# A change to a kernel

A Trainium2 kernel in raw Bass. Each change is traced through the code before it is run; then its result is given, and at the end why.

## The inputs

From the reference program:

~~~python
kernel_name = 'mk_lm_tower_d1_tok_ids512_r4_312ec1'
~~~

The reference program's inputs, by name, type and shape:

~~~text
x: int32 [128, 128]
L0_tok_pos_table: float32 [512, 128]
L0_tok_nest_table: float32 [16, 128]
L0_tok_seg_table: float32 [8, 128]
L0_tok_W: float32 [384, 128]
L0_attn_wq: float32 [128, 8, 64]
L0_attn_bq: float32 [8, 64]
L0_attn_wk: float32 [128, 8, 64]
L0_attn_bk: float32 [8, 64]
L0_attn_wv: float32 [128, 8, 64]
L0_attn_bv: float32 [8, 64]
L0_attn_wo: float32 [8, 64, 128]
L0_attn_bo: float32 [128]
L0_ffn_router_w: float32 [8, 128]
L0_ffn_router_b: float32 [8]
L0_ffn_fc1_w: float32 [8, 512, 128]
L0_ffn_fc1_b: float32 [8, 512]
L0_ffn_fc2_w: float32 [8, 128, 256]
L0_ffn_fc2_b: float32 [8, 128]
~~~

## The kernel

This version passes the check below. Parts that the changes do not touch are left out, as marked.

~~~python
import numpy as np
import concourse.bass as bass
from concourse import mybir
from concourse.alu_op_type import AluOpType as ALU
from contextlib import ExitStack
S = 128
D = 128
HEADS, HD = 8, 64
PAIRS = HEADS // 2
NEST, SEG = 16, 8
PARTS = 3
CODES = PARTS * (NEST + SEG)
EXPERTS, HID = 8, 256
FC1 = 2 * HID
GB = 4
OB = 2 * GB
NEG_INF = -10000000000.0
HUGE = 3.0e38
EPS = 1e-5
# ... lines 20 to 27 stand in the diff
    for k in range(OB):
        half, n = k // GB, k % GB
# ... lines 30 to 35 stand in the diff
        steps.append(("value", half + 1, n))
        late("mix", k - 1)
        steps.append(("exp", k, 0))
        steps.append(("key", half + 1, n))
        if n == 0:
            late("route_ranks", g - 1)
        elif n == 1:
            late("route_norm", g)
            steps.append(("onehot", half + 2))
        elif n == 2:
            late("route_normT", g)
        elif n == 3:
            late("route_logits", g)
        late("mixT", k - 1)
        steps.append(("exp", k, 1))
        if n == 0:
            late("route_rows", g - 1)
            late("scatter", g - 1, 0)
        elif n == 1:
            steps.append(("embed", half + 2))
            steps.append(("residual", half + 1))
            late("route_weight", g - 1)
            late("route_scale", g)
        elif n == 2:
            steps.append(("norm", half + 2))
            late("scatter", g - 1, 1)
# ... lines 62 to 71 stand in the diff
def build(nc, a, out, hmid, codes_dram, xs, ys, spare, nseq):
    F32, F32R, BF16, I32 = mybir.dt.float32, mybir.dt.float32r, mybir.dt.bfloat16, mybir.dt.int32
# ... lines 74 to 76 left out
    octets = nseq // OB
    chunks = 4 if nseq == 128 else 2
    per_chunk = octets // chunks
# ... lines 80 to 85 stand in the diff
            return ctx.enter_context(nc.sbuf_tensor(name, shape, dt))
        def sem(name):
            return ctx.enter_context(nc.semaphore(name))
        led = []
        def led_sem(name):
            s = sem(name)
            led.append(s)
            return s
        ident = sb("ident", [128, 128])
# ... lines 95 to 115 left out
        xT_hi = [sb(f"xT_hi{i}", [D, GB * S], F32R) for i in range(2)]
        xT_lo = [sb(f"xT_lo{i}", [D, GB * S], F32R) for i in range(2)]
# ... lines 118 to 121 left out
        def scratch(room, parts, cols, dt=F32):
            at = taken[room]
# ... lines 124 to 137 left out
        masked = [sb(f"masked{i}", [S, HEADS, S]) for i in range(2)]
        neg_max = [sb(f"neg_max{i}", [S, HEADS]) for i in range(2)]
        probs = [sb(f"probs{i}", [S, HEADS, S]) for i in range(2)]
        sums = [sb(f"sums{i}", [S, HEADS]) for i in range(2)]
        inv_sums = sb("inv_sums", [S, HEADS])
        probsT = sb("probsT", [S, HEADS, S])
# ... lines 144 to 147 left out
        earlier = sb("earlier", [128, 128], BF16)
        ones = sb("ones", [128, 128], BF16)
# ... lines 150 to 163 left out
        rows_all = sb("rows_all", [S, 2, per_chunk * OB], I32)
        weights_all = sb("weights_all", [S, 2, per_chunk * OB])
        ends = sb("ends", [1, EXPERTS], I32)
        tile_no = sb("tile_no", [1, TILES]); tiles_f = sb("tiles_f", [1, EXPERTS]); tiles_i = sb("tiles_i", [1, EXPERTS], I32)
        tiles_end = sb("tiles_end", [1, EXPERTS]); passed = masked[0][0:1].rearrange("p a b -> p (a b)")[:, 0:TILES * EXPERTS].rearrange("p (t e) -> p t e", e=EXPERTS)
        tab = sb("tab", [1, 4, TILES]); tile_row = sb("tile_row", [1, TILES], I32); tile_expert = sb("tile_expert", [1, TILES], I32)
        zeros = sb("zeros", [S, D])
        w1_hi = sb("w1_hi", [D, EXPERTS * FC1], F32R); w1_lo = sb("w1_lo", [D, EXPERTS * FC1], F32R)
        w1_raw = [kT[1], qT[1]]
# ... lines 173 to 185 stand in the diff
        s_codes_out = sem("s_codes_out"); s_pool = sem("s_pool"); s_dve = sem("s_dve"); s_table_ps = sem("s_table_ps")
        s_table = sem("s_table"); s_whi = sem("s_whi"); s_wlo = sem("s_wlo"); s_out = sem("s_out")
        codes_in = [led_sem("codes_in0"), led_sem("codes_in1")]
        onehot_ready = led_sem("onehot_ready"); embed_full = led_sem("embed_full"); embedded = led_sem("embedded")
        moments_ready = led_sem("moments_ready"); normed_ready = led_sem("normed_ready"); normT_full = led_sem("normT_full")
        xhi_ready = led_sem("xhi_ready"); xlo_ready = led_sem("xlo_ready")
        qk_full = led_sem("qk_full"); qk_ready = led_sem("qk_ready"); v_full = led_sem("v_full"); v_ready = led_sem("v_ready")
        scores_full = led_sem("scores_full"); masked_ready = led_sem("masked_ready"); max_ready = led_sem("max_ready")
        probs_ready = led_sem("probs_ready"); pTa_full = led_sem("pTa_full"); pTb_full = led_sem("pTb_full")
        pTa_ready = led_sem("pTa_ready"); pTb_ready = led_sem("pTb_ready"); mix_full = led_sem("mix_full")
        mixed_ready = led_sem("mixed_ready"); mixT_full = led_sem("mixT_full"); mixT_ready = led_sem("mixT_ready")
        project_full = led_sem("project_full"); h2_ready = led_sem("h2_ready")
        h2_stored = [led_sem("h2_stored0"), led_sem("h2_stored1")]
        var_ready = led_sem("var_ready"); var2_ready = led_sem("var2_ready"); rstd_ready = led_sem("rstd_ready"); rstd2_ready = led_sem("rstd2_ready")
        bn_done = led_sem("bn_done"); inv_ready = led_sem("inv_ready"); h2_part = led_sem("h2_part")
        p_own = sem("p_own")
        residual_ready = led_sem("residual_ready")
        bn2_done = led_sem("bn2_done"); moments2_ready = led_sem("moments2_ready"); normed2_ready = led_sem("normed2_ready")
        x2T_full = led_sem("x2T_full"); x2T_ready = led_sem("x2T_ready"); logits_full = led_sem("logits_full")
        logits_ready = led_sem("logits_ready"); top_ready = led_sem("top_ready"); top_at_ready = led_sem("top_at_ready")
        top_no_ready = led_sem("top_no_ready"); gap_ready = led_sem("gap_ready"); chosen_ready = led_sem("chosen_ready")
        picked_ready = led_sem("picked_ready"); gap_exp_ready = led_sem("gap_exp_ready")
        gap_one_ready = led_sem("gap_one_ready"); weight0_ready = led_sem("weight0_ready"); weight1_ready = led_sem("weight1_ready")
        weights_kept = led_sem("weights_kept"); ranks_full = led_sem("ranks_full"); ranks_ready = led_sem("ranks_ready")
        filled_step = led_sem("filled_step"); rows_a = led_sem("rows_a"); rows_b = led_sem("rows_b"); rows_c = led_sem("rows_c")
        row_ready = led_sem("row_ready"); rows_kept = led_sem("rows_kept"); filled_next = led_sem("filled_next")
# ... lines 212 to 242 stand in the diff
                sp.sem_inc(s, LEAD)
            sp.dma_start(x_raw[:], a["x"]).then_inc(s_x, 16)
# ... lines 245 to 264 left out
            for n in range(EXPERTS):
                sp.dma_start(xs[EXPERTS * R + n * S:EXPERTS * R + (n + 1) * S], zeros[:]).then_inc(s_trash, 16)
            sp.wait_ge(s_trash, 16 * EXPERTS)
            sp.wait_ge(s_bparts, 1)
            for n in range(PARTS):
                sp.dma_start(b1_parts[n:n + 1].rearrange("p (e n) -> p e n", e=EXPERTS), b_parts[n * EXPERTS:(n + 1) * EXPERTS, 0:FC1]).then_inc(s_bmoved, 16)
                sp.dma_start(b2_parts[n:n + 1].rearrange("p (e n) -> p e n", e=EXPERTS), b_parts[n * EXPERTS:(n + 1) * EXPERTS, FC1:]).then_inc(s_bmoved, 16)
# ... lines 272 to 274 left out
            sp.dma_start(cd[nseq:nseq + OB], codes_sb[0:OB]).then_inc(s_codes_out, 16)
            sp.wait_ge(s_codes_out, 32)
            def load_codes(G, par):
# ... lines 278 to 285 stand in the diff
                        load_codes(2 * o + 3, 1)
                    if st[0] == "route_norm":
                        G = 2 * o + st[1]
                        sp.wait_ge(h2_ready, LEAD + GB * (G + 1))
                        sp.dma_start(hview[G], h2[st[1] % 2][:]).then_inc(h2_stored[st[1] % 2], 16)
            def pad(c):
                sp.wait_ge(ends_ready, LEAD + c + 1)
                carry_wait(sp)
                for e in range(EXPERTS):
                    end = sp.value_load(ends[0:1, e:e + 1], min_val=0, max_val=EXPERTS * R - S)
                    sp.dma_start(xs[bass.ds(end, S)], zeros[:]).then_inc(padded, 16)
# ... lines 297 to 344 stand in the diff
            def link(ins):
                own[0] += 1
# ... lines 347 to 368 left out
            def step(o, st):
# ... lines 370 to 408 left out
                elif kind == "route_rows":
                    G, par = 2 * o + i, i % 2
                    pool.wait_ge(row_ready, LEAD + G + 1)
                    carry_wait(pool)
                    pool.tensor_copy(rows_all[:, :, bass.ds(place(o, i), GB)], row[par][:]).then_inc(rows_kept, 1)
                elif kind == "scatter":
                    par, k = i % 2, st[2]
                    for j in range(GB):
                        pool.indirect_dma_start(xs, bass.IndirectOffsetOnAxis(ap=row[par][:, k, j:j + 1].bitcast(U32), axis=0),
                                                normed2[par][:, j], None).then_inc(scattered[par], 16)
                elif kind == "route_weight":
                    G = 2 * o + i
                    pool.wait_ge(weight1_ready, LEAD + G + 1)
                    carry_wait(pool)
                    pool.tensor_copy(weights_all[:, :, bass.ds(place(o, i), GB)], weight[:]).then_inc(weights_kept, 1)
# ... lines 424 to 473 stand in the diff
            for n in range(EXPERTS):
                act.dma_start(ys[n * R:(n + 1) * R].rearrange("(p r) d -> p r d", p=S),
                              zeros[:].unsqueeze(1).broadcast_to([S, R // S, D])).then_inc(s_yzero, 16)
            act.dma_start(ys[EXPERTS * R:].rearrange("(p r) d -> p r d", p=S),
# ... lines 478 to 480 left out
            nc.scalar.copy(w_hi[:], w_raw[:]).then_inc(s_whi, 1)
            act.wait_ge(s_whi, 2)
            act.wait_ge(s_w1, 16 * 5)
            for n in range(2):
# ... lines 485 to 509 stand in the diff
                    G, par = 2 * o + i, i % 2
                    act.wait_ge(normT_full, LEAD + G + 1)
                    act.wait_ge(v_full, LEAD + GB * (G - 1))
                    act.wait_ge(qk_full, LEAD + 2 * PAIRS * (G - 1))
                    nc.scalar.copy(xT_hi[par][:], ps[:, ROT]).then_inc(xhi_ready, 1)
                elif kind in ("query", "key"):
                    G, par, pair = 2 * o + i, i % 2, st[2]
                    n = 2 * pair + (kind == "key")
                    act.wait_ge(qk_full, LEAD + 2 * PAIRS * G + n + 1)
                    if n == 0:
                        act.wait_ge(scores_full, LEAD + GB * (G - 1))
                    if kind == "query":
                        nc.scalar.activation(qT[par][:, pair], ps[:, QK], ACT.Identity, bias=bias_q8[:, pair:pair + 1],
                                             scale=HD ** -0.5).then_inc(qk_ready, 1)
                    else:
                        nc.scalar.activation(kT[par][:, pair], ps[:, QK], ACT.Identity, bias=bias_qk[:, 1, pair:pair + 1],
                                             scale=1.0).then_inc(qk_ready, 1)
                elif kind == "exp":
                    b, par, half = OB * o + i, i % 2, st[2]
                    if half == 0:
# ... lines 530 to 535 stand in the diff
                    if half == 1:
                        ins.then_inc(probs_ready, 1)
                elif kind == "probsT":
                    b = OB * o + i
                    act.wait_ge(pTa_full, LEAD + b + 1)
                    act.wait_ge(mix_full, LEAD + b)
                    nc.scalar.copy(probsT[:, 0:4], ps[:, PROBST]).then_inc(pTa_ready, 1)
                elif kind == "route_ranks":
                    G = 2 * o + i
                    act.wait_ge(gap_ready, LEAD + G + 1)
                    act.wait_ge(weight1_ready, LEAD + G)
                    nc.scalar.activation(gap_exp[:], gap[:], ACT.Exp).then_inc(gap_exp_ready, 1)
                elif kind == "mixT":
                    b = OB * o + i
                    act.wait_ge(mixT_full, LEAD + b + 1)
                    act.wait_ge(project_full, LEAD + b)
# ... lines 552 to 567 stand in the diff
            def link(ins):
                own[0] += 1
# ... lines 570 to 617 left out
            for n in range(2):
                dve.wait_ge(s_w1hi, n + 1)
                cols = slice(n * EXPERTS * FC1 // 2, (n + 1) * EXPERTS * FC1 // 2)
# ... lines 621 to 638 left out
            def step(o, st):
# ... lines 640 to 782 left out
            def table(c):
# ... lines 784 to 799 left out
                link(V.tensor_reduce(tab[:, 1], passed[:], AX, ALU.add))
                link(V.tensor_tensor(tab[:, 1], tile_no[:], tab[:, 1], ALU.subtract))
                link(V.tensor_scalar(tab[:, 1], tab[:, 1], float(S), None, ALU.mult))
                link(V.scalar_tensor_tensor(tab[:, 1], tab[:, 0], float(R), tab[:, 1], ALU.mult, ALU.add))
# ... lines 804 to 851 stand in the diff
            pe.wait_ge(s_w, 16 * 4)
            T.matmul(ps[:, ROT, 0:D], posT[:], w_emb[:, 0], start=True, stop=True, skip_group_check=True)
            T.matmul(ps[0:CODES, ROT, D:2 * D], nestT[:], w_emb[:, 1], start=False, stop=False, skip_group_check=True)
            T.matmul(ps[0:CODES, ROT, D:2 * D], segT[:], w_emb[:, 2], start=False, stop=True, skip_group_check=True).then_inc(s_table_ps, 1)
# ... lines 856 to 863 left out
            def step(o, st, last_rot):
# ... lines 865 to 895 left out
                elif kind in ("query", "key"):
                    pair = st[2]
# ... lines 898 to 902 left out
                    cols = slice(pair * 128, (pair + 1) * 128)
                    three(ps[:, QK], w_hi[:, w, cols], w_lo[:, w, cols], xT_hi[par][:], xT_lo[par][:]).then_inc(qk_full, 1)
                elif kind == "value":
# ... lines 906 to 909 left out
                    cols = slice(j * S, (j + 1) * S)
                    three(ps[:, ROT], xT_hi[par][:, cols], xT_lo[par][:, cols], w_hi[:, 2], w_lo[:, 2]).then_inc(v_full, 1)
                elif kind == "scores":
# ... lines 913 to 916 left out
                    cols = slice(j * S, (j + 1) * S)
                    for pair in range(PAIRS):
                        for e in range(2):
                            rows = slice(e * HD, (e + 1) * HD)
# ... lines 921 to 969 left out
                elif kind == "route_ranks":
                    wait_rot()
                    pe.wait_ge(picked_ready, LEAD + G + 1)
                    n = GB * EXPERTS
# ... lines 974 to 1018 stand in the diff
                for st in steps:
                    step(o, st, before)
                    if st[0] in ROT_STEPS:
# ... lines 1022 to 1037 stand in the diff
    nc = bacc.Bacc("TRN2", target_bir_lowering=False, num_devices=1)
    i = {k: np.asarray(v) for k, v in i.items()}
    nseq = i["x"].shape[0]
    nest, seg = i["L0_tok_nest_table"].T, i["L0_tok_seg_table"].T
# ... lines 1042 to 1057 left out
    a = {k: nc.dram_tensor("in_" + k, v.shape, mybir.dt.from_np(v.dtype), kind="ExternalInput").ap() for k, v in laid.items()}
    out = nc.dram_tensor("out_h", (nseq, S, D), mybir.dt.float32, kind="ExternalOutput").ap()
# ... lines 1060 to 1066 stand in the diff
    r = run(nc, [{"in_" + k: v for k, v in laid.items()}], core_ids=[0])
    return r.results[0]["out_h"]
~~~

## The check

Each version is built for the chip and then run in the instruction-level simulator with its race detector on. The run must end, and the outputs must be finite and agree with the reference within bounds. A version can fail by a data race, a semaphore race, a deadlock, NaN or inf, wrong values, a read of memory that it has not written, or a refusal by the build. The simulator fills memory that was never written with NaN and refuses most reads of bytes that still belong to an earlier tile.

## Change 1, to the kernel above

~~~diff
--- before.py
+++ after.py
@@ -20,8 +20,11 @@
 TABLE_STEPS = 13
 SW_LEAD = 16
 LEAD = 64
-def octet_steps(previous):
+def octet_steps(previous, combine):
     steps = []
+    def combining(*step):
+        if combine:
+            steps.append(step)
     def late(*step):
         if step[1] >= 0 or previous:
             steps.append(step)
@@ -30,6 +33,15 @@
         g = half - 1
         steps.append(("scores", k))
         late("project", k - 2)
+        if k == 0:
+            combining("total_load", 0)
+            combining("total_load", 1)
+            combining("total_rows", 0)
+        if k == 5:
+            combining("total_store", 0)
+        combining("gather", k)
+        if k > 0:
+            combining("total", k - 1)
         steps.append(("query", half + 1, n))
         steps.append(("max", k))
         late("probsT", k - 1)
@@ -62,10 +74,14 @@
         elif n == 3:
             steps.append(("normT", half + 2))
             late("route_choose", g)
+    combining("total", OB - 1)
+    combining("total_store", 1)
     return steps
+def combine_steps():
+    return [st for st in octet_steps(False, True) if st not in octet_steps(False, False)]
 def last_steps():
     return [(st[0], st[1] + (OB if st[0] in ("project", "probsT", "mix", "mixT") else 2), *st[2:])
-            for st in octet_steps(True) if st[1] < 0]
+            for st in octet_steps(True, False) if st[1] < 0]
 def first_steps():
     return ([(w, g) for g in range(2) for w in ("onehot", "embed", "norm", "normT")] + [("residual", 0)] +
             [(w, 0, n) for n in range(PAIRS) for w in ("query", "value", "key")])
@@ -80,6 +96,7 @@
     U32 = mybir.dt.uint32
     R = per_chunk * OB * S + S
     TILES = 2 * per_chunk * OB + EXPERTS
+    QUADS = TILES // 4
     ctx = ExitStack()
     with ctx:
         def sb(name, shape, dt=F32):
@@ -173,13 +190,15 @@
         w2 = sb("w2", [128, EXPERTS * 2 * D])
         b_mask = sb("b_mask", [PARTS * EXPERTS, PARTS])
         b1_parts = sb("b1_parts", [PARTS, EXPERTS * FC1], BF16); b2_parts = sb("b2_parts", [PARTS, EXPERTS * D], BF16)
-        xt = [sb(f"xt{i}", [S, D]) for i in range(4)]
-        x3_hi = [sb(f"x3_hi{i}", [D, S], F32R) for i in range(2)]; x3_lo = [sb(f"x3_lo{i}", [D, S], F32R) for i in range(2)]
-        gate = [sb(f"gate{i}", [S, HID]) for i in range(2)]; act_out = [sb(f"act_out{i}", [S, HID]) for i in range(2)]
-        actT = [sb(f"actT{i}", [128, 2, S]) for i in range(2)]
-        y = [sb(f"y{i}", [S, D]) for i in range(4)]
+        gate = [sb(f"gate{i}", [S, HID]) for i in range(2)]
+        xt = [probs[0][:, i * GB:(i + 1) * GB] for i in range(2)]
+        y = [probs[1][:, i * GB:(i + 1) * GB] for i in range(2)]
+        x3_hi = [xT_hi[0], sb("x3_hi", [D, GB * S], F32R)]; x3_lo = [xT_lo[0], sb("x3_lo", [D, GB * S], F32R)]
+        act_out = [masked[1][:, 2 * i:2 * i + 2].rearrange("p a s -> p (a s)") for i in range(4)]
+        actT = [probsT[:, 2 * i:2 * i + 2] for i in range(4)]
         rows_now = sb("rows_now", [S, 2, OB], I32); weights_now = sb("weights_now", [S, 2, OB])
-        y_rows = sb("y_rows", [S, 2, OB, D]); h_back = sb("h_back", [S, OB, D])
+        y_rows = [sb(f"y_rows{i}", [S, 2, D]) for i in range(4)]
+        total = [sb(f"total{i}", [S, GB, D]) for i in range(2)]
         ps = ctx.enter_context(nc.psum_tensor("ps", [128, 8, 512], F32))
         SCORES, PROBST, MIX, MIXT, QK, ROT = 0, 2, 4, 5, 6, 7
         s_const = sem("s_const"); s_x = sem("s_x"); s_w = sem("s_w"); s_wqkv = sem("s_wqkv"); s_codes = sem("s_codes")
@@ -212,31 +231,32 @@
         scattered = [sem("scattered0"), sem("scattered1")]
         filled_start = led_sem("filled_start"); ends_ready = led_sem("ends_ready"); padded = led_sem("padded")
         table_own = led_sem("table_own"); table_ready = led_sem("table_ready")
-        xt_in = [led_sem(f"xt_in{i}") for i in range(4)]
+        xt_in = [led_sem(f"xt_in{i}") for i in range(2)]
         x3T_full = led_sem("x3T_full"); x3hi_ready = led_sem("x3hi_ready"); x3lo_ready = led_sem("x3lo_ready")
         fc1_full = led_sem("fc1_full"); gate_ready = led_sem("gate_ready"); act_ready = led_sem("act_ready")
         actT_full = led_sem("actT_full"); actT_ready = led_sem("actT_ready"); fc2_full = led_sem("fc2_full")
-        y_ready = led_sem("y_ready"); y_stored = [led_sem(f"y_stored{i}") for i in range(4)]
+        y_ready = led_sem("y_ready"); y_stored = [led_sem(f"y_stored{i}") for i in range(2)]
         rows_now_ready = led_sem("rows_now_ready"); weights_now_ready = led_sem("weights_now_ready")
-        y_in = sem("y_in"); h_in = led_sem("h_in"); half_total = led_sem("half_total"); total_ready = led_sem("total_ready")
-        out_stored = led_sem("out_stored")
+        y_in = [sem(f"y_in{i}") for i in range(4)]
+        h_in = [led_sem("h_in0"), led_sem("h_in1")]; half_total = led_sem("half_total"); total_ready = led_sem("total_ready")
+        out_stored = [led_sem("out_stored0"), led_sem("out_stored1")]
         s_w1 = sem("s_w1"); s_w1hi = sem("s_w1hi"); s_w1lo = sem("s_w1lo"); s_bias = sem("s_bias"); s_bparts = sem("s_bparts")
         s_bmoved = sem("s_bmoved"); s_zero = sem("s_zero"); s_yzero = sem("s_yzero"); wait_carried = sem("wait_carried"); s_trash = sem("s_trash"); s_pool2 = sem("s_pool2")
         block = ctx.enter_context(nc.Block())
         hview = hmid.rearrange("(g j) s d -> g s j d", j=GB)
         def carry_wait(eng):
             eng.sem_inc(wait_carried, 1)
-        XB, HB, AB, YB = 0, 2, 4, 6
-        def each_tile(eng, c, tile, kinds, lags):
-            def at(q, m):
-                tile(c, q, m, [x for x, lag in zip(kinds, lags) if 0 <= 4 * q + m - lag < TILES])
-            for m in range(4):
-                at(0, m)
-            with eng.Fori(1, TILES // 4) as q:
-                for m in range(4):
-                    tile(c, q, m, kinds)
-            for m in range(max(lags)):
-                at(TILES // 4, m)
+        XB, HB, AB, YB = 0, 1, 5, 7
+        def each_quad(eng, c, quad):
+            with eng.Fori(0, QUADS // 2 - 1) as pair:
+                quad(c, pair, 0)
+                quad(c, pair, 1)
+            quad(c, QUADS // 2 - 1, 0)
+            quad(c, QUADS // 2 - 1, 1, last=True)
+        def each_chunk(eng, chunk):
+            chunk(0, False)
+            with eng.Fori(1, chunks) as c:
+                chunk(c, True)
         @block.sync
         def _(sp):
             for s in led:
@@ -278,8 +298,10 @@
                 sp.wait_ge(onehot_ready, LEAD + G - 1)
                 sp.dma_start(code_rows[par][0:PARTS * NEST], codes_dram[0:1, bass.ds(G * GB * S, GB * S)].broadcast_to([PARTS * NEST, GB * S])).then_inc(codes_in[par], 16)
                 sp.dma_start(code_rows[par][PARTS * NEST:CODES], codes_dram[1:2, bass.ds(G * GB * S, GB * S)].broadcast_to([PARTS * SEG, GB * S])).then_inc(codes_in[par], 16)
-            def octet(o, steps):
+            def octet(o, c, steps):
                 for st in steps:
+                    if st[0] in ("total_load", "total_store"):
+                        combine(o - per_chunk, c - 1, st)
                     if st == ("scores", 0):
                         load_codes(2 * o + 2, 0)
                     if st == ("scores", 4):
@@ -297,48 +319,55 @@
                 sp.wait_ge(padded, LEAD + 16 * EXPERTS * (c + 1))
                 for par in range(2):
                     sp.wait_ge(scattered[par], SW_LEAD + 16 * 2 * GB * per_chunk * (c + 1))
+                for slot in range(4):
+                    sp.wait_ge(y_in[slot], SW_LEAD + 64 * per_chunk * c)
                 sp.wait_ge(table_ready, LEAD + 2 * (c + 1))
-            def tile(c, q, m, load=True, store=True):
-                i = 4 * q
-                n = c * TILES + i + m
-                if load:
-                    sp.wait_ge(x3T_full, LEAD + n - 3)
-                    carry_wait(sp)
-                    first = sp.value_load(tile_row[0:1, bass.ds(i + m, 1)], min_val=0, max_val=EXPERTS * R + EXPERTS * S - S)
-                    sp.dma_start(xt[m][:], xs[bass.ds(first, S)]).then_inc(xt_in[m], 16)
-                if store:
-                    sp.wait_ge(y_ready, LEAD + n - 3)
-                    carry_wait(sp)
-                    first = sp.value_load(tile_row[0:1, bass.ds(i + m - 4, 1)], min_val=0, max_val=EXPERTS * R + EXPERTS * S - S)
-                    sp.dma_start(ys[bass.ds(first, S)], y[m][:]).then_inc(y_stored[m], 16)
-            def combine(o):
-                sp.wait_ge(out_stored, LEAD + 16 * o)
-                sp.dma_start(h_back[:], hmid.rearrange("(o j) s d -> o s j d", j=OB)[o]).then_inc(h_in, 16)
-                sp.wait_ge(total_ready, LEAD + 2 * (o + 1))
-                sp.dma_start(out.rearrange("(o j) s d -> o s j d", j=OB)[o], h_back[:]).then_inc(out_stored, 16)
+            def row_of(c, tile):
+                return sp.value_load(tile_row[0:1, bass.ds(tile, 1)], min_val=0, max_val=EXPERTS * R + EXPERTS * S - S)
+            def load_quad(c, pair, z):
+                sp.wait_ge(x3T_full, LEAD + c * QUADS + 2 * pair + z - 1)
+                carry_wait(sp)
+                for j in range(4):
+                    first = row_of(c, 8 * pair + 4 * z + j)
+                    sp.dma_start(xt[z][:, j], xs[bass.ds(first, S)]).then_inc(xt_in[z], 16)
+            def quad(c, pair, z, last=False):
+                if not (isinstance(pair, int) and pair == QUADS // 2 - 1):
+                    load_quad(c, pair + 1, z)
+                sp.wait_ge(y_ready, LEAD + c * QUADS + 2 * pair + z + 1)
+                carry_wait(sp)
+                for j in range(4):
+                    first = row_of(c, 8 * pair + 4 * z + j)
+                    sp.dma_start(ys[bass.ds(first, S)], y[z][:, j]).then_inc(y_stored[z], 16)
+            def combine(o, c, st):
+                half = st[1]
+                if st[0] == "total_load":
+                    sp.wait_ge(out_stored[half], LEAD + 16 * o)
+                    for par in range(2):
+                        sp.wait_ge(h2_stored[par], LEAD + 16 * per_chunk * (c + 1))
+                    sp.dma_start(total[half][:], hmid.rearrange("(o h j) s d -> o h s j d", h=2, j=GB)[o, half]).then_inc(h_in[half], 16)
+                else:
+                    sp.wait_ge(total_ready, LEAD + OB * o + GB * (half + 1))
+                    sp.dma_start(out.rearrange("(o h j) s d -> o h s j d", h=2, j=GB)[o, half], total[half][:]).then_inc(out_stored[half], 16)
             load_codes(0, 0)
             load_codes(1, 1)
             sp.wait_ge(s_yzero, 16 * (EXPERTS + 1))
-            with sp.Fori(0, chunks) as c:
-                octet(c * per_chunk, octet_steps(False))
+            def chunk(c, before):
+                octet(c * per_chunk, c, octet_steps(False, before))
                 if per_chunk > 1:
                     with sp.Fori(1, per_chunk) as i:
-                        octet(c * per_chunk + i, octet_steps(True))
-                octet(c * per_chunk + per_chunk - 1, last_steps())
+                        octet(c * per_chunk + i, c, octet_steps(True, before))
+                octet(c * per_chunk + per_chunk - 1, c, last_steps())
                 pad(c)
-                for m in range(4):
-                    tile(c, 0, m, store=False)
-                with sp.Fori(1, TILES // 4) as q:
-                    for m in range(4):
-                        tile(c, q, m)
-                for m in range(4):
-                    tile(c, TILES // 4, m, load=False)
-                for par in range(2):
-                    sp.wait_ge(h2_stored[par], LEAD + 16 * per_chunk * (c + 1))
-                carry_wait(sp)
-                with sp.Fori(0, per_chunk) as i:
-                    combine(c * per_chunk + i)
-            sp.wait_ge(out_stored, LEAD + 16 * octets)
+                for z in range(2):
+                    load_quad(c, 0, z)
+                each_quad(sp, c, quad)
+            each_chunk(sp, chunk)
+            with sp.Fori(0, per_chunk) as i:
+                for st in combine_steps():
+                    if st[0] in ("total_load", "total_store"):
+                        combine((chunks - 1) * per_chunk + i, chunks - 1, st)
+            for half in range(2):
+                sp.wait_ge(out_stored[half], LEAD + 16 * octets)
         @block.gpsimd
         def _(pool):
             own = [0]
@@ -424,50 +453,60 @@
             def place(o, i):
                 return (2 * local[0] + i) * GB
             local = [0]
+            def combine(o, c, i, st):
+                if st[0] == "total_rows":
+                    for z in range(2):
+                        pool.wait_ge(y_stored[z], LEAD + 64 * (QUADS // 2) * (c + 1))
+                    for slot in range(4):
+                        pool.wait_ge(y_in[slot], SW_LEAD + 64 * o)
+                    carry_wait(pool)
+                    pool.tensor_copy(rows_now[:], rows_all[:, :, bass.ds(i * OB, OB)]).then_inc(rows_now_ready, 1)
+                    pool.wait_ge(total_ready, LEAD + OB * o)
+                    pool.wait_ge(rows_now_ready, LEAD + o + 1)
+                    carry_wait(pool)
+                    pool.tensor_copy(weights_now[:], weights_all[:, :, bass.ds(i * OB, OB)]).then_inc(weights_now_ready, 1)
+                    pool.wait_ge(weights_now_ready, LEAD + o + 1)
+                elif st[0] == "gather":
+                    j = st[1]
+                    pool.wait_ge(total_ready, LEAD + OB * o + j - 3)
+                    carry_wait(pool)
+                    for k in range(2):
+                        pool.indirect_dma_start(y_rows[j % 4][:, k], None, ys,
+                                                bass.IndirectOffsetOnAxis(ap=rows_now[:, k, j:j + 1].bitcast(U32), axis=0)).then_inc(y_in[j % 4], 16)
             pool.wait_ge(s_zero, 1)
-            for n, s in enumerate(scattered + [y_in]):
+            for n, s in enumerate(scattered + y_in):
                 pool.dma_start(spare[n:n + 1], zeros[0:1]).then_inc(s, SW_LEAD)
             pool.wait_ge(s_wqkv, 16 * 8)
             pool.wait_ge(s_pool, 1)
             for st in first_steps():
                 step(0, st)
-            with pool.Fori(0, chunks) as c:
+            def octet(c, i, steps):
+                local[0] = i
+                for st in steps:
+                    step(c * per_chunk + i, st)
+                    combine((c - 1) * per_chunk + i, c - 1, i, st)
+            def chunk(c, before):
                 pool.wait_ge(table_ready, LEAD + 2 * c)
                 pool.wait_ge(filled_next, LEAD + 2 * per_chunk * c)
                 pool.wait_ge(ends_ready, LEAD + c)
                 carry_wait(pool)
                 pool.tensor_copy(filled[:, 0], region[:]).then_inc(filled_start, 1)
                 pool.wait_ge(filled_start, LEAD + c + 1)
-                local[0] = 0
-                for st in octet_steps(False):
-                    step(c * per_chunk, st)
+                octet(c, 0, octet_steps(False, before))
                 if per_chunk > 1:
                     with pool.Fori(1, per_chunk) as i:
-                        local[0] = i
-                        for st in octet_steps(True):
-                            step(c * per_chunk + i, st)
-                local[0] = per_chunk - 1
-                for st in last_steps():
-                    step(c * per_chunk + per_chunk - 1, st)
+                        octet(c, i, octet_steps(True, before))
+                steps = last_steps()
+                n = steps.index(("route_ranks", 1)) + 1
+                octet(c, per_chunk - 1, steps[:n])
                 pool.wait_ge(filled_next, LEAD + 2 * per_chunk * (c + 1))
                 carry_wait(pool)
                 pool.tensor_copy(ends[:], filled[0:1, 0]).then_inc(ends_ready, 1)
-                for m in range(4):
-                    pool.wait_ge(y_stored[m], LEAD + 16 * (TILES // 4) * (c + 1))
-                carry_wait(pool)
-                with pool.Fori(0, per_chunk) as i:
-                    o = c * per_chunk + i
-                    pool.wait_ge(y_in, SW_LEAD + 16 * 2 * OB * o)
-                    carry_wait(pool)
-                    pool.tensor_copy(rows_now[:], rows_all[:, :, bass.ds(i * OB, OB)]).then_inc(rows_now_ready, 1)
-                    pool.wait_ge(total_ready, LEAD + 2 * o)
-                    pool.wait_ge(rows_now_ready, LEAD + o + 1)
-                    carry_wait(pool)
-                    pool.tensor_copy(weights_now[:], weights_all[:, :, bass.ds(i * OB, OB)]).then_inc(weights_now_ready, 1)
-                    for j in range(OB):
-                        for k in range(2):
-                            pool.indirect_dma_start(y_rows[:, k, j], None, ys,
-                                                    bass.IndirectOffsetOnAxis(ap=rows_now[:, k, j:j + 1].bitcast(U32), axis=0)).then_inc(y_in, 16)
+                octet(c, per_chunk - 1, steps[n:])
+            each_chunk(pool, chunk)
+            with pool.Fori(0, per_chunk) as i:
+                for st in combine_steps():
+                    combine((chunks - 1) * per_chunk + i, chunks - 1, i, st)
         @block.scalar
         def _(act):
             act.wait_ge(s_zero, 1)
@@ -485,25 +524,21 @@
                 nc.scalar.copy(w1_hi[:, n * EXPERTS * FC1 // 2:(n + 1) * EXPERTS * FC1 // 2],
                                w1_raw[n][:].rearrange("p a b -> p (a b)")).then_inc(s_w1hi, 1)
             act.wait_ge(s_w1lo, 2)
-            def tile(c, q, m, kinds):
-                i = 4 * q
-                n = c * TILES + i
-                if "x" in kinds:
-                    k, par = n + m, m % 2
-                    act.wait_ge(x3T_full, LEAD + k + 1)
-                    act.wait_ge(fc1_full, LEAD + k - 1)
-                    nc.scalar.copy(x3_hi[par][:], ps[:, XB + par, 0:S]).then_inc(x3hi_ready, 1)
-                if "h" in kinds:
-                    k, par = n + m - 1, (m - 1) % 2
-                    act.wait_ge(fc1_full, LEAD + k + 1)
-                    act.wait_ge(act_ready, LEAD + k - 1)
-                    nc.scalar.activation(gate[par][:], ps[:, HB + par, 0:HID], ACT.Silu).then_inc(gate_ready, 1)
-                if "y" in kinds:
-                    k, par, slot = n + m - 3, (m - 3) % 2, (m - 3) % 4
-                    act.wait_ge(fc2_full, LEAD + k + 1)
-                    turn = c * (TILES // 4) + (q if m == 3 else q - 1)
-                    act.wait_ge(y_stored[slot], LEAD + 16 * turn)
-                    nc.scalar.copy(y[slot][:], ps[:, YB + par, 0:D]).then_inc(y_ready, 1)
+            chunk_now = [0]
+            def halve(c, pair, z):
+                act.wait_ge(x3T_full, LEAD + c * QUADS + 2 * pair + z + 1)
+                nc.scalar.copy(x3_hi[z][:], ps[:, XB]).then_inc(x3hi_ready, 1)
+            def quad(c, pair, z, last=False):
+                Q, n = c * QUADS + 2 * pair + z, c * TILES + 8 * pair + 4 * z
+                for j in range(4):
+                    act.wait_ge(fc1_full, LEAD + n + j + 1)
+                    act.wait_ge(act_ready, LEAD + n + j - 1)
+                    nc.scalar.activation(gate[j % 2][:], ps[:, HB + j, 0:HID], ACT.Silu).then_inc(gate_ready, 1)
+                    if j == 1 and not last:
+                        halve(c, pair + z, 1 - z)
+                act.wait_ge(fc2_full, LEAD + n + 4)
+                act.wait_ge(y_stored[z], LEAD + 64 * (c * (QUADS // 2) + pair))
+                nc.scalar.copy(y[z], ps[:, YB]).then_inc(y_ready, 1)
             def step(o, st):
                 kind, i = st[0], st[1]
                 if kind == "normT":
@@ -530,6 +565,9 @@
                         act.wait_ge(max_ready, LEAD + b + 1)
                         act.wait_ge(pTb_full, LEAD + b - 1)
                         act.wait_ge(mixed_ready, LEAD + b - 1)
+                        if i == 1:
+                            for z in range(2):
+                                act.wait_ge(y_stored[z], LEAD + 64 * (QUADS // 2) * chunk_now[0])
                     for n in range(half * PAIRS, (half + 1) * PAIRS):
                         ins = nc.scalar.activation(probs[par][:, n], masked[par][:, n], ACT.Exp, bias=neg_max[par][:, n:n + 1],
                                                    scale=1.0, accum_out=sums[par][:, n:n + 1])
@@ -552,16 +590,19 @@
                     nc.scalar.copy(mixedT[:], ps[:, MIXT]).then_inc(mixT_ready, 1)
             for st in first_steps():
                 step(0, st)
-            with act.Fori(0, chunks) as c:
-                for st in octet_steps(False):
+            def chunk(c, before):
+                chunk_now[0] = c
+                for st in octet_steps(False, before):
                     step(c * per_chunk, st)
                 if per_chunk > 1:
                     with act.Fori(1, per_chunk) as i:
-                        for st in octet_steps(True):
+                        for st in octet_steps(True, before):
                             step(c * per_chunk + i, st)
                 for st in last_steps():
                     step(c * per_chunk + per_chunk - 1, st)
-                each_tile(act, c, tile, ("x", "h", "y"), (0, 1, 3))
+                halve(c, 0, 0)
+                each_quad(act, c, quad)
+            each_chunk(act, chunk)
         @block.vector
         def _(dve):
             own = [0]
@@ -804,48 +845,62 @@
                 assert n[0] == TABLE_STEPS
                 V.tensor_copy(tile_row[:], tab[:, 1]).then_inc(table_ready, 1)
                 V.tensor_scalar(tile_expert[:], tab[:, 0], float(EXPERTS - 1), None, ALU.min).then_inc(table_ready, 1)
-            def tile(c, q, m, kinds):
-                i = 4 * q
-                n = c * TILES + i
-                if "x" in kinds:
-                    k, par = n + m, m % 2
-                    dve.wait_ge(x3hi_ready, LEAD + k + 1)
-                    V.tensor_tensor(x3_lo[par][:], ps[:, XB + par, 0:S], x3_hi[par][:].bitcast(F32), ALU.subtract).then_inc(x3lo_ready, 1)
-                if "h" in kinds:
-                    k, par = n + m - 1, (m - 1) % 2
-                    dve.wait_ge(gate_ready, LEAD + k + 1)
-                    dve.wait_ge(actT_full, LEAD + k - 1)
-                    V.tensor_tensor(act_out[par][:], gate[par][:], ps[:, HB + par, HID:FC1], ALU.mult).then_inc(act_ready, 1)
-                if "a" in kinds:
-                    k, par = n + m - 2, m % 2
-                    dve.wait_ge(actT_full, LEAD + k + 1)
-                    dve.wait_ge(fc2_full, LEAD + k - 1)
-                    V.tensor_copy(actT[par][:], ps[:, AB + par, 0:HID].rearrange("p (a s) -> p a s", a=2)).then_inc(actT_ready, 1)
+            def rest(c, pair, z):
+                Q = c * QUADS + 2 * pair + z
+                dve.wait_ge(x3hi_ready, LEAD + Q + 1)
+                V.tensor_tensor(x3_lo[z][:], ps[:, XB], x3_hi[z][:].bitcast(F32), ALU.subtract).then_inc(x3lo_ready, 1)
+            def quad(c, pair, z, last=False):
+                n = c * TILES + 8 * pair + 4 * z
+                def act(j):
+                    dve.wait_ge(gate_ready, LEAD + n + j + 1)
+                    V.tensor_tensor(act_out[j], gate[j % 2][:], ps[:, HB + j, HID:FC1], ALU.mult).then_inc(act_ready, 1)
+                def actT_out(j):
+                    dve.wait_ge(actT_full, LEAD + n + j + 1)
+                    if j == 0:
+                        dve.wait_ge(fc2_full, LEAD + n)
+                    V.tensor_copy(actT[j], ps[:, AB + j // 2, (j % 2) * HID:(j % 2 + 1) * HID].rearrange("p (a s) -> p a s", a=2)).then_inc(actT_ready, 1)
+                act(0)
+                act(1)
+                actT_out(0)
+                if not last:
+                    rest(c, pair + z, 1 - z)
+                act(2)
+                actT_out(1)
+                act(3)
+                actT_out(2)
+                actT_out(3)
+            def add(o, j):
+                half = j // GB
+                dve.wait_ge(y_in[j % 4], SW_LEAD + 32 * (2 * o + half + 1))
+                if j % GB == 0:
+                    dve.wait_ge(h_in[half], LEAD + 16 * (o + 1))
+                if j == 0:
+                    dve.wait_ge(weights_now_ready, LEAD + o + 1)
+                rows = total[half][:, j % GB]
+                V.scalar_tensor_tensor(rows, y_rows[j % 4][:, 0], weights_now[:, 0, j:j + 1], rows, ALU.mult, ALU.add).then_inc(half_total, 1)
+                dve.wait_ge(half_total, LEAD + OB * o + j + 1)
+                V.scalar_tensor_tensor(rows, y_rows[j % 4][:, 1], weights_now[:, 1, j:j + 1], rows, ALU.mult, ALU.add).then_inc(total_ready, 1)
             link(V.memset(tab[:, 3], 0.0))
             for st in first_steps():
                 step(0, st)
-            with dve.Fori(0, chunks) as c:
-                for st in octet_steps(False):
-                    step(c * per_chunk, st)
+            def octet(c, i, steps):
+                for st in steps:
+                    step(c * per_chunk + i, st)
+                    if st[0] == "total":
+                        add((c - 1) * per_chunk + i, st[1])
+            def chunk(c, before):
+                octet(c, 0, octet_steps(False, before))
                 if per_chunk > 1:
                     with dve.Fori(1, per_chunk) as i:
-                        for st in octet_steps(True):
-                            step(c * per_chunk + i, st)
-                for st in last_steps():
-                    step(c * per_chunk + per_chunk - 1, st)
+                        octet(c, i, octet_steps(True, before))
+                octet(c, per_chunk - 1, last_steps())
                 table(c)
-                each_tile(dve, c, tile, ("x", "h", "a"), (0, 1, 2))
-                with dve.Fori(0, per_chunk) as i:
-                    o = c * per_chunk + i
-                    dve.wait_ge(y_in, SW_LEAD + 16 * 2 * OB * (o + 1))
-                    dve.wait_ge(h_in, LEAD + 16 * (o + 1))
-                    dve.wait_ge(weights_now_ready, LEAD + o + 1)
-                    for k in range(2):
-                        for j in range(OB):
-                            ins = V.scalar_tensor_tensor(h_back[:, j], y_rows[:, k, j], weights_now[:, k, j:j + 1],
-                                                         h_back[:, j], ALU.mult, ALU.add)
-                        ins.then_inc(total_ready, 1)
-                        dve.wait_ge(total_ready, LEAD + 2 * o + k + 1)
+                rest(c, 0, 0)
+                each_quad(dve, c, quad)
+            each_chunk(dve, chunk)
+            with dve.Fori(0, per_chunk) as i:
+                for j in range(OB):
+                    add((chunks - 1) * per_chunk + i, j)
         @block.tensor
         def _(pe):
             T = nc.tensor
@@ -974,45 +1029,59 @@
                     T.matmul(ps[:, ROT, 0:n], earlier[:], picked[:].rearrange("p j e -> p (j e)"), start=True, stop=True)
                     T.matmul(ps[:, ROT, n:2 * n], ones[:], picked[:].rearrange("p j e -> p (j e)"), start=True,
                              stop=True).then_inc(ranks_full, 1)
-            def tile(c, q, m, kinds):
-                i = 4 * q
-                n = c * TILES + i
-                if "x" in kinds:
-                    k, par = n + m, m % 2
-                    pe.wait_ge(xt_in[m], LEAD + 16 * (c * (TILES // 4) + q + 1))
-                    pe.wait_ge(x3lo_ready, LEAD + k - 1)
-                    T.transpose(ps[:, XB + par, 0:S], xt[m][:], ident[:]).then_inc(x3T_full, 1)
-                if "h" in kinds:
-                    k, par = n + m - 1, (m - 1) % 2
-                    e = pe.value_load(tile_expert[0:1, bass.ds(i + m - 1, 1)], min_val=0, max_val=EXPERTS - 1)
-                    pe.wait_ge(act_ready, LEAD + k - 1)
-                    cols = bass.ds(e * FC1, FC1)
-                    T.matmul(ps[:, HB + par], ones[0:PARTS], b1_parts[:, cols], start=True, stop=False)
-                    pe.wait_ge(x3lo_ready, LEAD + k + 1)
-                    T.matmul(ps[:, HB + par], x3_hi[par][:], w1_hi[:, cols], start=False, stop=False)
-                    T.matmul(ps[:, HB + par], x3_lo[par][:], w1_hi[:, cols], start=False, stop=False)
-                    T.matmul(ps[:, HB + par], x3_hi[par][:], w1_lo[:, cols], start=False, stop=True).then_inc(fc1_full, 1)
-                if "a" in kinds:
-                    k, par = n + m - 2, m % 2
-                    pe.wait_ge(act_ready, LEAD + k + 1)
-                    pe.wait_ge(actT_ready, LEAD + k - 1)
+            def rows_in(c, pair, z):
+                Q = c * QUADS + 2 * pair + z
+                pe.wait_ge(xt_in[z], LEAD + 64 * (c * (QUADS // 2) + pair + 1))
+                for j in range(4):
+                    ins = T.transpose(ps[:, XB, j * S:(j + 1) * S], xt[z][:, j], ident[:])
+                ins.then_inc(x3T_full, 1)
+            def quad(c, pair, z, last=False):
+                Q, n = c * QUADS + 2 * pair + z, c * TILES + 8 * pair + 4 * z
+                expert = {}
+                def fc1(j):
+                    expert[j] = e = pe.value_load(tile_expert[0:1, bass.ds(8 * pair + 4 * z + j, 1)], min_val=0, max_val=EXPERTS - 1)
+                    cols, rows = bass.ds(e * FC1, FC1), slice(j * S, (j + 1) * S)
+                    if j == 0:
+                        pe.wait_ge(x3lo_ready, LEAD + Q + 1)
+                    T.matmul(ps[:, HB + j], ones[0:PARTS], b1_parts[:, cols], start=True, stop=False)
+                    T.matmul(ps[:, HB + j], x3_hi[z][:, rows], w1_hi[:, cols], start=False, stop=False)
+                    T.matmul(ps[:, HB + j], x3_lo[z][:, rows], w1_hi[:, cols], start=False, stop=False)
+                    T.matmul(ps[:, HB + j], x3_hi[z][:, rows], w1_lo[:, cols], start=False, stop=True).then_inc(fc1_full, 1)
+                def transpose(j):
+                    pe.wait_ge(act_ready, LEAD + n + j + 1)
                     for half in range(2):
-                        ins = T.transpose(ps[:, AB + par, half * S:(half + 1) * S], act_out[par][:, half * 128:(half + 1) * 128], ident[:])
+                        at = (j % 2) * HID + half * S
+                        ins = T.transpose(ps[:, AB + j // 2, at:at + S], act_out[j][:, half * 128:(half + 1) * 128], ident[:])
                     ins.then_inc(actT_full, 1)
-                if "y" in kinds:
-                    k, par = n + m - 3, (m - 3) % 2
-                    e = pe.value_load(tile_expert[0:1, bass.ds(i + m - 3, 1)], min_val=0, max_val=EXPERTS - 1)
-                    pe.wait_ge(y_ready, LEAD + k - 1)
-                    T.matmul(ps[:, YB + par, 0:D], ones[0:PARTS], b2_parts[:, bass.ds(e * D, D)], start=True, stop=False)
-                    pe.wait_ge(actT_ready, LEAD + k + 1)
+                def fc2(j):
+                    e = expert[j]
+                    dst = ps[:, YB, j * D:(j + 1) * D]
+                    if j == 0:
+                        pe.wait_ge(y_ready, LEAD + Q)
+                    pe.wait_ge(actT_ready, LEAD + n + j + 1)
+                    T.matmul(dst, ones[0:PARTS], b2_parts[:, bass.ds(e * D, D)], start=True, stop=False)
                     for half in range(2):
-                        ins = T.matmul(ps[:, YB + par, 0:D], actT[par][:, half], w2[:, bass.ds(e * 2 * D + half * D, D)],
+                        ins = T.matmul(dst, actT[j][:, half], w2[:, bass.ds(e * 2 * D + half * D, D)],
                                        start=False, stop=(half == 1))
                     ins.then_inc(fc2_full, 1)
+                fc1(0)
+                fc1(1)
+                if not last:
+                    rows_in(c, pair + z, 1 - z)
+                transpose(0)
+                fc1(2)
+                transpose(1)
+                fc2(0)
+                fc1(3)
+                transpose(2)
+                fc2(1)
+                transpose(3)
+                fc2(2)
+                fc2(3)
             ROT_STEPS = ("embed", "normT", "value", "project", "route_normT", "route_logits", "route_ranks")
             pe.wait_ge(s_w1, 16 * 5)
             pe.wait_ge(s_bmoved, 16 * 2 * PARTS)
-            last_rot = [st for st in octet_steps(True) if st[0] in ROT_STEPS][-1]
+            last_rot = [st for st in octet_steps(True, False) if st[0] in ROT_STEPS][-1]
             def next_octet(st):
                 return (st[0], st[1] - (OB if st[0] == "project" else 2), *st[2:])
             def run(o, steps, before):
@@ -1022,16 +1091,18 @@
                         before = st
             run(0, first_steps(),
                 ("value", -1, 3))
-            with pe.Fori(0, chunks) as c:
-                run(c * per_chunk, octet_steps(False), ("value", 0, 3))
+            def chunk(c, before):
+                run(c * per_chunk, octet_steps(False, before), ("value", 0, 3))
                 if per_chunk > 1:
                     with pe.Fori(1, per_chunk) as i:
-                        run(c * per_chunk + i, octet_steps(True), next_octet(last_rot))
+                        run(c * per_chunk + i, octet_steps(True, before), next_octet(last_rot))
                 run(c * per_chunk + per_chunk - 1, last_steps(), last_rot)
                 pe.wait_ge(ranks_ready, LEAD + 2 * per_chunk * (c + 1))
                 pe.wait_ge(table_ready, LEAD + 2 * (c + 1))
-                each_tile(pe, c, tile, ("x", "h", "a", "y"), (0, 1, 2, 3))
-                pe.wait_ge(y_ready, LEAD + TILES * (c + 1))
+                rows_in(c, 0, 0)
+                each_quad(pe, c, quad)
+                pe.wait_ge(y_ready, LEAD + QUADS * (c + 1))
+            each_chunk(pe, chunk)
 def kernel(**i):
     import concourse.bacc as bacc
     from concourse.bass_utils import run_bass_kernel_spmd as run
@@ -1060,7 +1131,7 @@
     hmid = nc.dram_tensor("hmid", (nseq, S, D), mybir.dt.float32, kind="Internal").ap()
     rows = EXPERTS * ((nseq // (4 if nseq == 128 else 2)) * S + S) + EXPERTS * S
     xs = nc.dram_tensor("xs", (rows, D), mybir.dt.float32, kind="Internal").ap()
-    spare = nc.dram_tensor("spare", (3, D), mybir.dt.float32, kind="Internal").ap()
+    spare = nc.dram_tensor("spare", (6, D), mybir.dt.float32, kind="Internal").ap()
     ys = nc.dram_tensor("ys", (rows, D), mybir.dt.float32, kind="Internal").ap()
     codes = nc.dram_tensor("codes", (2, (nseq + OB) * S), mybir.dt.bfloat16, kind="Internal").ap()
     build(nc, a, out, hmid, codes, xs, ys, spare, nseq)
~~~

### Trace

1. Hunks in order.
 - `octet_steps(previous, combine)` gains total_load, total_rows, gather, total and total_store; `combine_steps` is new.
 - `QUADS = TILES // 4`.
 - Buffers: `xt` is in probs[0], `y` in probs[1], `x3_hi[0]`/`x3_lo[0]` in xT_hi[0]/xT_lo[0], `act_out` in masked[1], `actT` in probsT. `y_rows` has four slots and `total` two halves.
 - Semaphores: xt_in and y_stored drop to 2, y_in rises to 4, h_in and out_stored to 2.
 - Banks: XB 0, HB 1-4, AB 5-6, YB 7.
 - SP: quad loads and stores, with the combine spread over the next chunk.
 - Pool: gathers per step, and `ends` copied earlier.
 - ACT, DVE, PE: quads instead of tiles.
 - `spare` has 6 rows.

2. Trip counts. TILES = 16·per_chunk + 8, so QUADS = 4·per_chunk + 2, which is even. With per_chunk 4: TILES 72, QUADS 18, the pair loop runs 0..7, then pair 8 twice. `halve(c, pair + z, 1 - z)` names quad Q+1 for both z, and `last=True` omits it. SP skips the load at pair 8. Counts agree.

3. Space. Removed: xt 2048, x3 2048, act_out 2048, actT 2048, y 2048, y_rows 8192, h_back 4096 bytes = 22528. Added: x3 4096, y_rows 4096, total 4096 = 12288. The sum shrinks. Semaphores rise by one net; `spare` has six rows for scattered + y_in = 6.

4. Does x3_hi[0] destroy live data? The octet ends having run normT 2 and 3 of the next octet. Group 2 (par 0) was consumed by `("query"/"value"/"key", 2, n)` in half 1; group 3 (par 1) is still needed. Only xT_hi[0] is reused; x3_hi[1] is new. `halve(c,0,0)` waits for x3T_full, which PE raises after those matmuls. Safe.

5. probs[0] as xt. SP's `pad` waits for table_ready of this chunk, after DVE's last steps. Reuse: loading quad Q+2 waits x3T_full >= LEAD + Q + 1, so transposes of quad Q are done. In the next chunk, `exp 0` follows ACT's halves, each of which waited for x3T_full. Closed.

6. probs[1] as y. The stores read it by DMA. ACT's next-quad copy waits `y_stored[z] >= LEAD + 64*(...+pair)`. The first exp on par 1 is i == 1, which waits 64·(QUADS//2)·chunk_now on both semaphores: 576 per earlier chunk at QUADS 18. That line covers the alias.

7. act_out and actT. DVE rewrites act_out[j] after its own `actT_full >= n+j+1` wait of the previous quad. actT[0..3] are rewritten after `fc2_full >= LEAD + n`. The next chunk's probsT writes wait on PE transposes issued after all fc2. No overlap remains. The ACT copy of [128,512] into a [128,4,128] view has the same shapes as the existing probsT copy.

8. Combine counts. Per octet each y_in slot gets 2 gathers × 2 DMAs × 16 = 64. `add` waits SW_LEAD + 32·(2o+half+1); for o = 0, j = 5, slot 1 that is +64, both pairs. Gather j waits total_ready >= OB·o + j − 3, so add j−4 has finished and only one pair is in flight per slot. No mixed increment can satisfy the wait. total_store(0) waits +4 and total_store(1) waits +8; reload waits for out_stored.

9. Could rows_all be overwritten before the combine reads it? In octet i, Pool copies slice i at k = 0. route_rows carries index −2 or −1 there, so it writes octet i−1's slice; last_steps writes the final slice after its copy. ys stores of the new chunk wait for y_in in `pad`. Gathers wait for y_stored of the old chunk. Closed. Who raises filled_next is not printed, so the earlier `ends` copy cannot be decided beyond its printed wait.

10. Deadlock. In a quad PE runs fc1(0), fc1(1), rows_in, transpose(0), fc1(2), transpose(1), fc2(0), fc1(3), transpose(2), fc2(1), transpose(3), fc2(2), fc2(3). DVE runs act 0, act 1, out 0, rest, act 2, out 1, act 3, out 2, out 3. Each wait is met by an earlier item: fc2(0) needs out 0, transpose(2) needs act 2, act 3 needs gate 3 from fc1(3). SP's load for Q+1 was issued before its y_ready wait for Q. It proceeds.

11. PSUM by bank. Bank 0: rows_in(Q+1) follows fc1(0) of Q, which waited for `x3lo_ready >= Q+1`. Banks 1-4: fc1(j) of Q+1 follows PE's act_ready waits of Q. Bank 7: fc2(0) waits for y_ready, and ACT reads after all four fc2. These are ordered.

12. Banks 5 and 6. transpose(j) writes `AB + j // 2`, so tiles 0,1 share bank 5 and 2,3 share bank 6, at columns 0..255 and 256..511. `transpose(1)` waits only `act_ready >= n+2`, raised by act(1). DVE issues actT_out(0), which reads bank 5, after act(1). Does anything hold transpose(1) until that read ends? `fc2(0)` carries the `actT_ready >= n+1` wait, but PE issues it after transpose(1). fc1(2) between them has no wait on DVE. So nothing does.

13. The second pair is tighter. transpose(3) waits for `act_ready >= n+4`, raised by act(3). DVE's next instruction after act(3) is actT_out(2), reading bank 6. The earlier fc2(1) waits only for actT_ready n+2. The same event therefore releases a PE write and a DVE read of bank 6, all 128 partitions. The old code had AB + par, one bank per tile, and waited for actT_ready k−1 before reuse.

14. Columns are disjoint, so values are not in question. The Trainium skill's PSUM page says that two engines in one bank and quadrant collide even at different addresses, and that the hardware does not arbitrate. Across quads it is ordered: fc2(3) waits for actT_ready n+4 before the next transpose(0).

15. Weighing. Aliases, counts and queue order close. The one unordered pair is PE's transpose(3)/transpose(1) against DVE's actT_out(2)/actT_out(0) in banks 6 and 5, present in every quad. The expected failure is a PSUM bank conflict in the first quad. What remains uncertain is whether disjoint columns of one bank are reported; if not, the version would pass.

Verdict before the run: it fails with a data race (chance of passing: 37 in 100).

### Result

The version failed with a data race.

~~~text
PsumBankConflict: PSUM bank conflict (core 0): PE WRITE(ps) and the earlier DVE READ(ps) both use PSUM bank 5, partitions 0-31, and nothing orders them: the earlier instruction is DVE instruction #718 and engine PE is only synchronized with DVE instructions through #717.
Prior Instruction I-5518 : DVE TensorCopy wait:S[fc2_full]>=R[DVE_tmp_5515] out=[dt.float32@probsT_set:[[1024, 128], [1, 256]]] in=[dt.float32@ps_set+2560:[[4096, 128], [1, 256]]]  update:S[actT_ready]++1
Current Instruction I-8299 :  PE Matmult wait:S[act_ready]>=R[PE_tmp_8296] out=[dt.float32@ps_set+2816:[[4096, 128], [1, 128]]] in=[dt.float32@ident_set:[[128, 128], [1, 128]], dt.float32@masked1_set+256:[[1024, 128], [1, 128]]] start_tensor_calc=True stop_tensor_calc=True is_transpose=True tile_size=(128, 128) tile_position=(0, 0) 
~~~

## Trying a fix

Steps 12 and 13 found this fault. Prior I-5518 is `actT_out(0)`: it reads `ps_set+2560`, bank 5. Current I-8299 is `transpose(1)`: it writes at 2816 from `masked1_set+256`, which is `act_out[1]`, under `act_ready` alone. `transpose(3)` needs the same `actT_ready` wait for bank 6.

~~~diff
--- before.py
+++ after.py
@@ -1049,4 +1049,6 @@
                     T.matmul(ps[:, HB + j], x3_hi[z][:, rows], w1_lo[:, cols], start=False, stop=True).then_inc(fc1_full, 1)
                 def transpose(j):
+                    if j % 2:
+                        pe.wait_ge(actT_ready, LEAD + n + j)
                     pe.wait_ge(act_ready, LEAD + n + j + 1)
                     for half in range(2):
~~~

`transpose(1)` now waits for n + 1 and `transpose(3)` for n + 3, the completions of `actT_out(0)` and `actT_out(2)`. No cycle arises: each awaited copy needs transposes and gates that PE has already issued. Counts and space stay the same. The remaining risk is a second fault hidden behind the first, in the combine spread over the next chunk or in the earlier `ends` copy, where some waits stand in left-out lines. The printed orders there close. Chance of passing: 82 in 100.

The patched version passed the check.

The run confirms that the added `actT_ready` wait clears the reported conflict; it was not run on a chip. No run tested bank 6 alone. The patch cures the fault and gives up the overlap of each odd transpose with the preceding copy. Issuing `fc2(0)` before `transpose(1)` and `fc2(2)` before `transpose(3)` would also bring the waits in time; that order was not run. The forecast's "gates that PE has already issued" is false: ACT issues them, after `fc1` matmuls that PE has already issued, so there is still no cycle.

## Why change 1 failed

The deciding rule is on the Trainium skill's PSUM page: two engines in one bank and quadrant collide even at disjoint columns, with an error and wrong reads, so overlapping accesses would harm a chip too. How often they overlap there is not run. Before the change each tile's transposes had the bank `AB + par`, and PE reused it only after DVE's copy of the tile two earlier.

The trace in hindsight. The forecast was right. Step 12 decided it, naming the exact pair and the wait that comes too late. Three clauses are off, without changing the verdict. Step 12 reads as if `fc1(2)` stood between `transpose(1)` and `fc2(0)`, but by the list in step 10 PE issues it before `transpose(1)`. Step 14 says that disjoint columns put values out of question, but the PSUM page says that colliding reads mostly return wrong data even then. Step 13 calls the second pair tighter, but both have the same shape: after `act(1)` as after `act(3)`, the copy that reads the bank is DVE's next instruction, and it also waits for its own `actT_full` count. The result settles the doubt in step 15: disjoint columns of one bank are reported.

Step 13's second pair, in bank 6, is real by the printed lines, but the message does not show it. The patched version orders it with the same added line. Step 9 left the order behind `filled_next` open, on lines not printed; the pass of the patched version raises no objection to it.

To carry over. When a change packs two tiles' transposes into one PSUM bank, check that the second tile's write and the other engine's read of the first are ordered, whichever comes first, since separate columns do not separate accesses in a bank and quadrant.
